# A change to a kernel

A Trainium2 kernel in raw Bass. Each change is traced through the code before it is run; then its result is given, and at the end why.

## The inputs

The reference program's inputs, by name, type and shape:

~~~text
x: float32 [2, 256, 64, 64]
L0_conv_gn_scale: float32 [256]
L0_conv_gn_bias: float32 [256]
L0_conv_w_qkv: float32 [768, 256]
L0_conv_b_qkv: float32 [768]
L0_conv_w_proj: float32 [256, 256]
L0_conv_b_proj: float32 [256]
L1_conv_bn1_g: float32 [256]
L1_conv_bn1_b: float32 [256]
L1_conv_qkv_dw: float32 [256, 1, 3, 3]
L1_conv_qkv_pw: float32 [768, 256]
L1_conv_rel_table: float32 [961, 8]
L1_conv_nq_g: float32 [8, 32]
L1_conv_nq_b: float32 [8, 32]
L1_conv_nk_g: float32 [8, 32]
L1_conv_nk_b: float32 [8, 32]
L1_conv_out_dw: float32 [256, 1, 3, 3]
L1_conv_out_pw: float32 [256, 256]
L1_conv_bn2_g: float32 [256]
L1_conv_bn2_b: float32 [256]
L1_conv_mlp_w: float32 [256, 256]
L2_conv_Wq: float32 [128, 256]
L2_conv_bq: float32 [128]
L2_conv_Wk: float32 [128, 256]
L2_conv_bk: float32 [128]
L2_conv_Wv: float32 [128, 256]
L2_conv_bv: float32 [128]
L2_conv_Wcat: float32 [1, 256]
L2_conv_Wexp: float32 [256, 128]
L2_conv_bexp: float32 [256]
L3_conv_gamma: float32 [256]
L3_conv_beta: float32 [256]
~~~

## The kernel

This version passes the check below. Parts that the changes do not touch are left out, as marked.

~~~python
from contextlib import ExitStack
import concourse.bass as bass
from concourse import mybir
F32 = mybir.dt.float32
BF16 = mybir.dt.bfloat16
U32 = mybir.dt.uint32
ALU = mybir.AluOpType
ACT = mybir.ActivationFunctionType
AX = mybir.AxisListType
ds = bass.ds
P = 128
B, C, IMG = 2, 256, 64
HW = IMG * IMG
KT = C // P
TB = 512
NTB = HW // TB
# ... lines 17 to 42 left out
PROJ_SLOTS = (5, 7)
LO_ROW = 32
PARTS = 4
CONSTS = 6
PE_NORM_SLOTS = (9, 11, 13, 15)
ACT_NORM_SLOT = 12
DVE_NORM_SLOTS = (8, 10, 12, 14, 15)
X_PIECES = 2
LAG = 2
V_LAG = 3
TAIL_AT = 1
assert max(PROJ_SLOTS) < TURN_SLOT
HEADS1, RS = 8, 16
D1 = C // HEADS1
NKEY = RS * RS
JT = NKEY // P
REP = IMG // RS
TABLE = 2 * RS - 1
# ... lines 61 to 67 stand in the diff
KV_AT = 4
EPS_BN = 1e-5
EPS_LN = 1e-6
RATIO = (IMG - 1) / (RS - 1)
PERIOD = 5
PERIOD_ROWS = int(PERIOD * RATIO)
GROUPS = RS // PERIOD
assert PERIOD_ROWS == PERIOD * RATIO and GROUPS * PERIOD + 1 == RS and GROUPS * PERIOD_ROWS + 1 == IMG
E2 = C // 2
NSEL = C // 32
EPS_L3 = 1e-5
BIAS_RUN = (RS - 1) * TABLE + RS + (P // RS) * TABLE
VEC_NAMES = {"gn_scale": KT, "gn_bias": KT, "b_qk": NH, "b_v": KT, "b_proj": KT,
             "bn1_g": KT, "bn1_b": KT, "dw1": KT * 9, "dw2": KT * 9, "nq_g": KT, "nq_b": KT, "bn2_g": KT,
             "bn2_b": KT, "bexp": KT, "bq": 1, "bk": 1, "bv": 1, "wq_c": 1, "wk_c": 1, "gamma": KT, "beta": KT}
VEC, NVEC = {}, 0
for _name, _n in VEC_NAMES.items():
    VEC[_name] = NVEC
# ... lines 86 to 90 left out
def build(nc, x, w_qkv_t, w_proj_t, vectors, w1_t, w_out_t, mlp_t, k_norm, rel_table, w2_qk, w2_v_t, w2_exp_t, out):
    ctx = ExitStack()
    with ctx:
        def sb(name, shape, dt=F32):
            return ctx.enter_context(nc.sbuf_tensor(name, shape, dt))
        def sem(name):
            return ctx.enter_context(nc.semaphore(name))
# ... lines 98 to 105 left out
        def col(name, k=0, n=1):
            return vec[:, VEC[name] + k:VEC[name] + k + n]
# ... lines 108 to 158 left out
        H = late([P, KT, PAD, PAD])
        Z = late([P, KT, HW])
# ... lines 161 to 164 left out
        diag = [late([P, KT, taps, P]) for taps in PE_TAPS]
# ... lines 166 to 168 left out
        rows_n, part_n = KT * RS * IMG, KT * (PERIOD - 1) * GROUPS * IMG
        shared = late([P, rows_n + part_n])
        rows_i = shared[:, 0:rows_n].rearrange("p (k r c) -> p k r c", k=KT, r=RS)
        part_i = shared[:, rows_n:].rearrange("p (k r c) -> p k r c", k=KT, r=PERIOD - 1)
        zi = late([P, KT, NKEY])
        z_rev = shared[:, 0:KT * NKEY].rearrange("p (k n) -> p k n", k=KT)
        kn = shared[:, KT * NKEY:KT * NKEY + JT * C].rearrange("p (j c) -> p j c", j=JT)
        k_sq = shared[:, KT * NKEY + JT * C:KT * NKEY + 2 * JT * C].rearrange("p (j c) -> p j c", j=JT)
        o_part = shared[:, 0:2 * KT * TB].rearrange("p (a k n) -> p a k n", a=2, k=KT)
        q_rs = shared[:, 2 * KT * TB:2 * KT * TB + TB]
        q_sd = shared[:, 2 * KT * TB + TB:2 * KT * TB + 2 * TB]
# ... lines 180 to 203 left out
        xsum = late([P, B, KT, NTB])
        xs = late([P, B, KT])
        v_sum = late([P, B])
        mixed = late([P, B, KT])
        s_relu = carve(2 * TB, "a", "n", a=2)
        sums3 = late([P, 2, B, KT, NTB])
        tot3 = late([P, KT, 2, B])
        junk = carve(TB)
        xt = carve(4 * C, "r", "c", r=4)
        gram_s = carve(KT * C, "k", "c", k=KT)
        gram_01 = carve(P)
        cos = carve(KT * C, "k", "c", k=KT)
        top = late([P, KT, 8])
        top_i = late([P, KT, 8], U32)
        top_f = late([P, KT, 8])
        count = late([P, C])
        pick = carve(KT * C, "k", "c", k=KT)
# ... lines 221 to 226 stand in the diff
        misc = ctx.enter_context(nc.psum_tensor("misc", [P, TB], F32))
        bank = [st[0][:, 0, :], st[0][:, 1, :], st[1][:, 0, :], st[1][:, 1, :], mx[0][:, :], mx[1][:, :],
                pvo[:, :], misc[:, :]]
        consts_ready = sem("consts_ready")
        ident_ready = sem("ident_ready")
        x_loaded = [[[sem(f"x{b}_{k}_{piece}_loaded") for piece in range(X_PIECES)] for k in range(KT)] for b in range(B)]
        weights_loaded = sem("weights_loaded")
        pool_chain = sem("pool_chain")
        dve_chain = sem("dve_chain")
        ch_mean_ready = sem("ch_mean_ready")
        group_mean_ready = sem("group_mean_ready")
        ch_spread_ready = sem("ch_spread_ready")
        group_var_ready = sem("group_var_ready")
        sd_ready = sem("sd_ready")
        affine_ready = sem("affine_ready")
        bias_ready = sem("bias_ready")
        bv_ready = sem("bv_ready")
# ... lines 244 to 271 left out
        o_copied = sem("o_copied")
        o_norm_ready = sem("o_norm_ready")
        proj_ready = sem("proj_ready")
        y_added = sem("y_added")
        layer0_done = sem("layer0_done")
        early_stats = sem("early_stats")
        weights1_loaded = sem("weights1_loaded")
        weights2_loaded = sem("weights2_loaded")
        table_loaded = sem("table_loaded")
        pool1_chain = sem("pool1_chain")
        dve1_chain = sem("dve1_chain")
        var1_ready = sem("var1_ready")
        sd1_ready = sem("sd1_ready")
        affine1_ready = sem("affine1_ready")
        border_ready = sem("border_ready")
        diag_ready = sem("diag_ready")
        wq1_ready = sem("wq1_ready")
        h_ready = sem("h_ready")
# ... lines 290 to 295 stand in the diff
        k_var_ready = sem("k_var_ready")
        k_sd_ready = sem("k_sd_ready")
        kn_ready = sem("kn_ready")
        kk_ready = sem("kk_ready")
        kvm_ready = sem("kvm_ready")
        kvc_ready = sem("kvc_ready")
        bias_part = sem("bias_part")
        bias_v_ready = sem("bias_v_ready")
        q_ready = sem("q_ready")
        q_kept = sem("q_kept")
        q_sq_ready = sem("q_sq_ready")
        q_var_part = sem("q_var_part")
        q_sd_ready = sem("q_sd_ready")
        q_rs_ready = sem("q_rs_ready")
        q_rs_spread = sem("q_rs_spread")
        q_rs_copied = sem("q_rs_copied")
        o_scaled = sem("o_scaled")
        o_ready = sem("o_ready")
        o_placed = sem("o_placed")
# ... lines 315 to 337 left out
        pick_ready = sem("pick_ready")
        pick_turned = sem("pick_turned")
        pick_t_ready = sem("pick_t_ready")
        group_sums = sem("group_sums")
        var3_ready = sem("var3_ready")
        sd3_ready = sem("sd3_ready")
        affine3_ready = sem("affine3_ready")
        out_ready = [sem(f"out_ready{k}") for k in range(KT)]
        stored = sem("stored")
        def exps(g, j):
            return g * NPAIR + (j + 1)
        def pvs(g, j):
            return g * NPAIR + (j + 1 + NBUF)
        def pool_summed(g, j):
            return g * POOL_PAIRS + (POOL_PAIRS + j + 1)
        def dve_summed(g, j):
            return g * DVE_PAIRS + (DVE_PAIRS + j + 1)
        CONSTS1 = KT * sum(PE_TAPS) + TILE_HEADS + KT + 1
# ... lines 356 to 364 stand in the diff
        @block.sync
        def _(sp):
            for b in range(B):
                for k in range(KT):
                    for piece in range(X_PIECES):
                        cols = slice(piece * HW // X_PIECES, (piece + 1) * HW // X_PIECES)
                        sp.dma_start(X[:, b, k, cols], x_t[b, :, k, cols]).then_inc(x_loaded[b][k][piece], 16)
                if b == 0:
                    sp.dma_start(vec[:, :], vectors).then_inc(weights_loaded, 16)
                    sp.dma_start(wqkv[:, :, :], w_qkv_t.rearrange("(k p) o -> p k o", p=P)).then_inc(weights_loaded, 16)
                    sp.dma_start(wproj[:, :, :], w_proj_t.rearrange("(k p) o -> p k o", p=P)).then_inc(weights_loaded, 16)
                    for half in range(2):
                        sp.dma_start(wproj2[half * DH:(half + 1) * DH, :, :],
                                     w_proj_t.rearrange("(h d) o -> d h o", d=DH)).then_inc(weights_loaded, 16)
            def load_weights():
                for dst, src in ((w1, w1_t), (w_out, w_out_t)):
                    sp.dma_start(dst[:, :, :], src.rearrange("(k p) o -> p k o", p=P)).then_inc(weights1_loaded, 16)
                sp.dma_start(k_gb[:, :, :], k_norm).then_inc(weights1_loaded, 16)
            def load_late_weights():
                sp.wait_ge(bias_part, B * KT)
                for dst, src in ((w_mlp, mlp_t), (w2v, w2_v_t)):
                    sp.dma_start(dst[:, :, :], src.rearrange("(k p) o -> p k o", p=P)).then_inc(weights2_loaded, 16)
                sp.dma_start(w2q[:, :, :], w2_qk).then_inc(weights2_loaded, 16)
                sp.dma_start(w2e[:, :], w2_exp_t).then_inc(weights2_loaded, 16)
            def load_table():
                for r in range(P // RS):
                    first = rel_table[:, r * TABLE:r * TABLE + BIAS_RUN]
                    src = bass.AP(first.tensor, first.offset, [[1, RS], [TABLE * TABLE, HEADS1], [1, BIAS_RUN]])
# ... lines 393 to 407 left out
        def _(pool):
# ... lines 409 to 426 left out
            def later_constants():
                pool.wait_ge(consts_ready, CONSTS)
                for n, name in enumerate(("dw1", "dw2")):
                    for k in range(KT):
                        for t in range(PE_TAPS[n]):
                            pool.tensor_scalar(diag[n][:, k, t, :], ident[:, :], col(name, k * 9 + t), 0.0,
                                               ALU.mult, ALU.add).then_inc(diag_ready, 1)
                pool.iota(count[:, :], pattern=[[1, C]], base=0, channel_multiplier=0,
                          allow_small_or_imprecise_dtypes=True).then_inc(diag_ready, 1)
                row0 = (NTB - 1) * TILE_HEADS
                pool.memset(var_cols[:, :], 0.0).then_inc(pool1_chain, 1)
                pool.memset(head_of[:, :], 1.0).then_inc(pool1_chain, 1)
                pool.wait_ge(pool1_chain, 2)
                for h in range(TILE_HEADS):
                    pool.tensor_copy(var_cols[:, row0 + h:row0 + h + 1], mean32[:, h * D1:h * D1 + 1])\
                        .then_inc(diag_ready, 1)
                for half in range(KT):
                    rows = head_of[half * VAR_ROWS:(half + 1) * VAR_ROWS, :]
                    pool.affine_select(out=rows, in_=rows, compare_op=ALU.is_ge, fill=0.0, base=0,
                                       pattern=[[1, NTB * P]], channel_multiplier=-D1).then_inc(pool1_chain, 1)
# ... lines 447 to 452 stand in the diff
                for j in range(1, POOL_PAIRS):
                    pool.wait_ge(exp_done, exps(g, j))
                    if j == 1:
                        pool.wait_ge(pool_total_ready, g + 1)
                        pool.tensor_tensor(acc_pool[:, :, :], prob[:, 0, :, :], prob[:, 1, :, :],
                                           ALU.add).then_inc(pool_sums, 2)
                    else:
                        pool.wait_ge(pool_sums, pool_summed(g, j - 1))
                        pool.tensor_tensor(acc_pool[:, :, :], acc_pool[:, :, :], prob[:, j % NBUF, :, :],
                                           ALU.add).then_inc(pool_sums, 1)
                pool.wait_ge(pool_sums, pool_summed(g, POOL_PAIRS - 1))
                pool.tensor_tensor(pool_total[:, :], acc_pool[:, 0, :], acc_pool[:, 1, :],
                                   ALU.add).then_inc(pool_total_ready, 1)
            for b in range(B):
                pool.wait_ge(b_out_ready, b + 1)
                pool.wait_ge(y_added, b * NH * NTB * KT + KT)
                for k in range(KT):
                    last = pool.tensor_scalar(Y[:, k, :], X[:, b, k, :], 1.0, b_out[:, k:k + 1], ALU.mult, ALU.add)
                last.then_inc(y_init, 1)
                with pool.Fori(0, NH) as h:
                    hh = h + b * NH
                    pool.wait_ge(y_added, hh * (NTB * KT) + KT)
                    pool.wait_ge(weights_loaded, 16 * 5)
                    pool.tensor_copy(wp_head[:, :], wproj2[:, ds(h, 1), :].rearrange("p a o -> p (a o)"))\
                        .then_inc(head_wp_ready, 1)
                    with pool.Fori(0, NTB) as tb:
                        sums(hh * NTB + tb)
            pool.wait_ge(layer0_done, B)
            for edge in (0, PAD - 1):
# ... lines 482 to 487 stand in the diff
                def high_parts(hh, i):
                    q, k = slice(0, DH), slice(DH, P)
                    cols = slice(i * TB, (i + 1) * TB)
                    act.wait_ge(qk_ready, hh * NTB + (i + 1))
                    for dst, half in ((q_hh[q, cols], q), (k_hl[k, cols], k)):
                        act.activation(dst, st[i // 2 % 2][half, i % 2, :], ACT.Identity,
                                       bias=b_head[half, 0:1]).then_inc(hi_done, 1)
                    act.wait_ge(hi_done, (hh * NTB + i) * PARTS + 2)
                    for dst, src in ((q_hh[k, cols], q_hh[q, cols]), (k_h1[k, cols], k_hl[k, cols])):
                        act.activation(dst, src, ACT.Copy).then_inc(hi_done, 1)
                def prepare(hh, tail):
                    if tail:
                        copy_out(hh * NTB + (-1))
                    act.wait_ge(head_w_ready, hh + 1)
                    for i in range(NTB + V_LAG):
                        if i < NTB:
                            high_parts(hh, i)
                        if i >= V_LAG:
                            i_v = i - V_LAG
                            act.wait_ge(v_ready, hh * NTB + (i_v + 1))
                            act.activation(v_sb[:, SUBS * i_v:SUBS * (i_v + 1), :],
                                           pvo[:, 0:SUBS * DH].rearrange("p (s d) -> p s d", d=DH),
                                           ACT.Copy).then_inc(v_copied, 1)
                def max_row(g, tb):
                    act.wait_ge(max_turned, g + 1)
                    act.activation(q_lm[0:LO_ROW + 1, ds(tb * TB, TB)], misc[0:LO_ROW + 1, :], ACT.Copy)\
                        .then_inc(max_row_ready, 1)
                def copy_out(g):
                    act.wait_ge(pv_done, pvs(g, NPAIR - 1))
                    act.activation(o_raw[:, :], pvo[:, :], ACT.Copy).then_inc(o_copied, 1)
                def step(g, tb, tail, turn, norm=False):
                    for j in range(NPAIR):
# ... lines 520 to 525 left out
                        act.activation(prob[:, j % NBUF, :, :], st[j % 2][:, :, :], ACT.Exp,
                                       scale=SCALE0).then_inc(exp_done, 1)
# ... lines 528 to 536 left out
                def steps(hh, norm=False):
                    max_row(hh * NTB, 0)
                    step(hh * NTB, 0, tail=False, turn=True)
                    with act.Fori(1, NTB - 1) as tb:
# ... lines 541 to 543 left out
                act.sem_inc(o_copied, 1)
                group_sd(0)
                for b in range(B):
                    prepare(b * NH, tail=b > 0)
                    with act.Fori(0, NH - 1) as h:
                        steps(h + b * NH)
                        prepare(h + (b * NH + 1), tail=True)
                    steps(b * NH + NH - 1, norm=b == 0)
                copy_out(B * NH * NTB - 1)
            def later_layers():
                def sqrt_of(dst, src, e):
                    return act.activation(dst, src, ACT.Sqrt, bias=eps[:, e:e + 1])
                def fill_h(b):
                    last = (NTB - 1, KT - 1)
                    for i in range(NTB):
                        if b > 0:
                            act.wait_ge(conv_step, conv_steps(2 * b - 1, min(i + 2, NTB)))
                            act.wait_ge(conv_part, convs(2 * b - 1, min(i + 2, NTB)))
                        for k in range(KT):
                            act.activation(H[:, k, 1 + i * ROWS:1 + (i + 1) * ROWS, 1:1 + IMG],
                                           X[:, b, k, i * TB:(i + 1) * TB].rearrange("p (r c) -> p r c", c=IMG), ACT.Identity,
                                           scale=bn[:, 2, k:k + 1], bias=bn[:, 3, k:k + 1])\
                                .then_inc(h_ready, 1 + KT if (i, k) == last else 1)
                def keys_and_queries(b):
                    act.wait_ge(conv_step, conv_steps(2 * b + 1, 0))
                    for i in range(NTB):
                        n = (b * NTB + i) * KT
                        for m in range(KT):
                            act.wait_ge(q_ready, n + m + 1)
                            q_bank = bank[i % 2 * 2 + m][:, :]
                            act.activation(H[:, m, 1 + i * ROWS:1 + (i + 1) * ROWS, 1:1 + IMG],
                                           q_bank.rearrange("p (r c) -> p r c", c=IMG), ACT.Copy).then_inc(q_kept, 1)
                            if i > 0:
                                act.wait_ge(q_var_part, n - KT + m + 1)
                            act.activation(q_sq[:, m, :], q_bank, ACT.Square).then_inc(q_sq_ready, 1)
                        if i == KV_AT:
                            for j in range(JT):
                                act.wait_ge(kv_ready, b * JT + j + 1)
                                act.activation(vv[:, j, :], bank[4 + j][:, C:2 * C], ACT.Copy).then_inc(v_got, 1)
                    act.wait_ge(k_var_ready, b + 1)
                    sqrt_of(k_st[:, 2, :, :], k_st[:, 1, :, :], 1).then_inc(k_sd_ready, 1)
                    act.wait_ge(q_var_part, (b + 1) * NTB * KT)
                    sqrt_of(q_sd[:, :], bank[7][:, :], 1).then_inc(q_sd_ready, 1)
                def outputs(b):
                    for i in range(NTB):
                        n = (b * NTB + i) * KT
                        for m in range(KT):
                            act.wait_ge(q_rs_spread, n + m + 1)
# ... lines 592 to 605 stand in the diff
                    for i in range(NTB):
                        n = b * NTB + i
                        if n >= 2:
                            act.wait_ge(mlp_ready, (n - 1) * KT)
                        for k in range(KT):
                            act.activation(relu_h[:, n % 2, k, :], X[:, b, k, i * TB:(i + 1) * TB], ACT.Relu,
                                           scale=bn[:, 2, k:k + 1], bias=bn[:, 3, k:k + 1]).then_inc(mlp_in, 1)
                def gates():
                    for n in range(B * NTB + 1):
                        if n < B * NTB:
                            act.wait_ge(gate_ready, n + 1)
                            if n >= 2:
                                act.wait_ge(x3_ready, (n - 1) * KT)
                            act.activation(s_relu[:, n % 2, :], bank[n % 2][:, :], ACT.Relu, bias=c2[:, 1:2])\
                                .then_inc(s_relu_ready, 1)
                        if n > 0:
                            b, i = (n - 1) // NTB, (n - 1) % NTB
                            for k in range(KT):
# ... lines 624 to 628 left out
                def layer23():
# ... lines 630 to 638 left out
                    for b in range(B):
                        for half in range(2):
                            xx = X[:, b, 0, half * HW // 2:(half + 1) * HW // 2]
                            act.activation(xx, xx, ACT.Identity, scale=st3[:, 4, 0, b:b + 1],
# ... lines 643 to 648 left out
        def _(dve):
            def attention_layer():
# ... lines 651 to 655 left out
                dve.sem_inc(mx_free, 2)
                dve.sem_inc(dve_sums, DVE_PAIRS)
                dve.sem_inc(y_added, KT)
# ... lines 659 to 683 left out
                def variance(b):
# ... lines 685 to 688 left out
                    dve.tensor_tensor(gn[:, 4, :], gn[:, 4, :], gn[:, 1, :], ALU.add).then_inc(ch_spread_ready, 1)
                def scale_and_shift(b):
                    dve.wait_ge(sd_ready, b + 1)
                    link(dve.reciprocal(gn[:, 5, :], gn[:, 3, :]))
                    link(dve.tensor_tensor(gn[:, 5, :], gn[:, 5, :], col("gn_scale", 0, KT), ALU.mult))
                    link(dve.tensor_tensor(gn[:, 6, :], gn[:, 2, :], gn[:, 5, :], ALU.mult))
                    dve.tensor_tensor(gn[:, 6, :], col("gn_bias", 0, KT), gn[:, 6, :], ALU.subtract)\
                        .then_inc(affine_ready, 1)
                def biases(b):
                    dve.wait_ge(bias_ready, b + 1)
                    link(dve.tensor_tensor(b_qk[:, :], misc[:, 8:8 + NH], col("b_qk", 0, NH), ALU.add))
                    dve.tensor_tensor(b_v[:, :], misc[:, 16:16 + KT], col("b_v", 0, KT), ALU.add).then_inc(bv_ready, 1)
                def out_bias(b):
                    dve.wait_ge(out_bias_ready, b + 1)
                    dve.tensor_tensor(b_out[:, :], misc[:, 24:24 + KT], col("b_proj", 0, KT), ALU.add).then_inc(b_out_ready, 1)
                    dve.wait_ge(b_out_ready, b + 1)
                def prepare(hh, h, tail, to):
                    dve.tensor_copy(b_head[:, :], b_qk[:, ds(h, 1)])
                    for k in range(KT):
                        dve.tensor_scalar(w_head[:, k, 0:2 * DH], wqkv[:, k, ds(h * (2 * DH), 2 * DH)],
                                          gn[:, 5, k:k + 1], None, ALU.mult)
                        last = dve.tensor_scalar(w_head[:, k, 2 * DH:QKV], wqkv[:, k, ds(h * DH + V_COL, DH)],
# ... lines 711 to 717 left out
                    for i in range(NTB + LAG):
# ... lines 719 to 721 left out
                        if i < NTB:
                            cols = slice(i * TB, (i + 1) * TB)
                            for dst, half, hi in ((q_lm[k, cols], q, q_hh[q, cols]), (k_hl[q, cols], k, k_hl[k, cols])):
                                dve.wait_ge(hi_done, (hh * NTB + i) * PARTS + 2)
                                dve.scalar_tensor_tensor(dst, st[i // 2 % 2][half, i % 2, :], b_head[half, 0:1], hi,
                                                         ALU.add, ALU.subtract).then_inc(lo_done, 1)
# ... lines 728 to 747 left out
                def pair_sum(g, i):
# ... lines 749 to 752 left out
                    else:
                        dve.wait_ge(dve_sums, dve_summed(g, i - 1))
                        dve.tensor_tensor(acc_dve[:, :, :], acc_dve[:, :, :], prob[:, j % NBUF, :, :],
                                          ALU.add).then_inc(dve_sums, 1)
                def all_sums(g):
                    pair_sum(g, DVE_PAIRS - 1)
                    dve.wait_ge(dve_sums, dve_summed(g, DVE_PAIRS - 1))
                    dve.tensor_tensor(total[:, :], acc_dve[:, 0, :], acc_dve[:, 1, :], ALU.add).then_inc(dve_folded, 1)
                    dve.wait_ge(dve_folded, g + 1)
                    dve.wait_ge(pool_total_ready, g + 2)
                    dve.tensor_tensor(total[:, :], total[:, :], pool_total[:, :], ALU.add).then_inc(total_ready, 1)
# ... lines 764 to 770 left out
                def add_out(g, tb, m, to):
                    dve.wait_ge(proj_ready, g * KT + (m + 1))
                    y = Y[:, m, ds(tb * TB, TB)]
                    dve.tensor_tensor(to[:, m, ds(tb * TB, TB)], misc[:, :], y, ALU.add).then_inc(y_added, 1)
# ... lines 775 to 793 left out
                def steps(hh, to, spare=None):
                    step(hh * NTB, 0, tail=False, turn=True, to=to)
                    with dve.Fori(1, NTB - 1) as tb:
# ... lines 797 to 824 left out
                def layer0_image(b):
                    dve.wait_ge(y_added, (b + 1) * NH * NTB * KT + KT)
                    dve.sem_inc(layer0_done, 1)
                    dve.wait_ge(layer0_done, b + 1)
                for b in range(B):
# ... lines 830 to 837 left out
                    with dve.Fori(0, NH - 1) as h:
                        steps(h + b * NH, Y)
                        prepare(h + (b * NH + 1), h + 1, tail=True, to=Y)
                    steps(b * NH + NH - 1, X[:, b, :, :], next_stats(b))
                tail_alone(B * NH * NTB - 1, NTB - 1, X[:, B - 1, :, :])
                layer0_image(B - 1)
            def later_layers():
# ... lines 845 to 849 left out
                def batch_stats(g, beta, n):
# ... lines 851 to 856 left out
                    for k in range(KT):
                        last = dve.bn_aggr(mv1[:, k, :], stats1[:, k, :, :, :].rearrange("p b i s -> p (b i s)"))
                    last.then_inc(var1_ready, 1)
                    dve.wait_ge(var1_ready, n)
                    dve.wait_ge(sd1_ready, n)
                    link1(dve.reciprocal(bn[:, 1, :], bn[:, 0, :]))
                    link1(dve.tensor_tensor(bn[:, 2, :], bn[:, 1, :], col(g, 0, KT), ALU.mult))
                    link1(dve.tensor_tensor(bn[:, 1, :], mv1[:, :, 0], bn[:, 2, :], ALU.mult))
                    dve.tensor_tensor(bn[:, 3, :], col(beta, 0, KT), bn[:, 1, :], ALU.subtract).then_inc(affine1_ready, 1)
                def centre_wq():
                    for k in range(KT):
                        w = w1[:, k, 0:C].rearrange("p (h d) -> p h d", d=D1)
                        link1(dve.tensor_reduce(q_mean[:, k, :], w, AX.X, ALU.add))
                        link1(dve.tensor_scalar(q_mean[:, k, :], q_mean[:, k, :], 1.0 / D1, None, ALU.mult))
                        dve.tensor_tensor(w, w, q_mean[:, k, :].unsqueeze(2).broadcast_to([P, HEADS1, D1]),
                                          ALU.subtract).then_inc(wq1_ready, 1)
                def convolve(n, name, after=None):
                    out_of = Z
# ... lines 875 to 881 stand in the diff
                                dst = out_of[:, k, ds(i * TB, TB)].rearrange("p (r c) -> p r c", c=IMG)
                                w = col(name, k * 9 + t)
                                if t == first:
                                    dve.wait_ge(conv_part, convs(n, i) + (k + 1))
                                    part = bank[k][:, :].rearrange("p (r c) -> p r c", c=IMG)
                                    dve.scalar_tensor_tensor(dst, src, w, part, ALU.mult, ALU.add)\
                                        .then_inc(conv_taken, 1)
                                else:
                                    if t == first + 1:
                                        dve.wait_ge(conv_taken, convs(n, i) + (k + 1 + KT))
# ... lines 892 to 897 stand in the diff
                    else:
                        blk(0)
                        with dve.Fori(1, NTB) as i:
                            blk(i)
                            after(i + (-1))
                        after(NTB - 1)
                def downsample(b):
                    dve.wait_ge(conv_step, conv_steps(2 * b + 1, 0))
                    if b > 0:
                        dve.wait_ge(kv_ready, b * JT)
                    weights = []
                    for r in range(1, PERIOD):
                        f = np_f32(r * RATIO - int(r * RATIO))
                        weights.append((np_f32(1.0 - f), f, int(r * RATIO)))
                    for k in range(KT):
                        src = Z[:, k, :].rearrange("p (r c) -> p r c", c=IMG)
                        dst = rows_i[:, k, :, :]
                        last = dve.tensor_copy(dst[:, 0:RS:PERIOD, :], src[:, 0:IMG:PERIOD_ROWS, :])
                        for r, (_, f, i0) in enumerate(weights):
                            tmp = part_i[:, k, r, :].rearrange("p (g c) -> p g c", c=IMG)
# ... lines 918 to 920 left out
                    for k in range(KT):
                        src = Z[:, k, :].rearrange("p (r c) -> p r c", c=IMG)
                        dst = rows_i[:, k, :, :]
                        for r, (w0, _, i0) in enumerate(weights):
                            tmp = part_i[:, k, r, :].rearrange("p (g c) -> p g c", c=IMG)
                            last = dve.scalar_tensor_tensor(
                                dst[:, r + 1:r + 2 + (GROUPS - 1) * PERIOD:PERIOD, :],
                                src[:, i0:i0 + 1 + (GROUPS - 1) * PERIOD_ROWS:PERIOD_ROWS, :], w0, tmp, ALU.mult, ALU.add)
                    link1(last)
                    for k in range(KT):
                        src = rows_i[:, k, :, :]
                        dst = zi[:, k, :].rearrange("p (r c) -> p r c", c=RS)
                        last = dve.tensor_copy(dst[:, :, 0:RS:PERIOD], src[:, :, 0:IMG:PERIOD_ROWS])
# ... lines 934 to 938 left out
                    for k in range(KT):
                        src = rows_i[:, k, :, :]
                        dst = zi[:, k, :].rearrange("p (r c) -> p r c", c=RS)
                        for r, (w0, _, i0) in enumerate(weights):
                            tmp = part_i[:, k, r, 0:RS * GROUPS].rearrange("p (r g) -> p r g", g=GROUPS)
                            last = dve.scalar_tensor_tensor(
                                dst[:, :, r + 1:r + 2 + (GROUPS - 1) * PERIOD:PERIOD],
                                src[:, :, i0:i0 + 1 + (GROUPS - 1) * PERIOD_ROWS:PERIOD_ROWS], w0, tmp, ALU.mult, ALU.add)
# ... lines 947 to 950 left out
                def keys(b):
# ... lines 952 to 957 left out
                    for j in range(JT):
                        last = dve.tensor_reduce(k_st[:, 0, j, :], per_head(bank[4 + j][:, 0:C]), AX.X, ALU.add)
# ... lines 960 to 966 left out
                    link1(dve.tensor_reduce(k_st[:, 1, :, :], k_sq[:, :, :].rearrange(heads, d=D1), AX.X, ALU.add))
# ... lines 968 to 976 left out
                    for j in range(JT):
                        last = dve.tensor_tensor(kn[:, j, :], kn[:, j, :], k_gb[:, 1, :], ALU.add)
                    last.then_inc(kn_ready, 1)
                    for m in range(KT):
                        dve.wait_ge(kk_ready, b * KT + m + 1)
                        link1(dve.tensor_tensor(kv[:, m, :], bank[6][:, m * P:(m + 1) * P], mean32[:, :], ALU.mult))
                        dve.tensor_scalar(kvg[:, m, :], kv[:, m, :], col("nq_g", m), None, ALU.mult).then_inc(kvm_ready, 1)
# ... lines 984 to 987 left out
                    for m in range(KT):
                        dve.wait_ge(bias_part, b * KT + m + 1)
                        dve.tensor_scalar(bias_v[:, m, :], bank[4 + m][:, 0:NKEY], 1.0 / D1, kv_c[:, m:m + 1],
                                          ALU.mult, ALU.add).then_inc(bias_v_ready, 1)
                    dve.wait_ge(bias_v_ready, (b + 1) * KT)
                def outputs(b):
                    for i in range(NTB):
# ... lines 995 to 1000 left out
                        for m in range(KT):
                            dve.wait_ge(o_scaled, n + m + 1)
                            for r in range(ROWS // REP):
                                cell = (i * (ROWS // REP) + r) * RS
                                row = 1 + i * ROWS + r * REP
                                last = dve.tensor_tensor(
                                    H[:, m, row:row + REP, 1:1 + IMG].rearrange("p r (a c) -> p r a c", c=REP),
                                    o_part[:, i % 2, m, r * REP * IMG:(r + 1) * REP * IMG]
                                    .rearrange("p (r a c) -> p r a c", a=RS, c=REP),
                                    bias_v[:, m, cell:cell + RS].unsqueeze(1).unsqueeze(3).broadcast_to([P, REP, RS, REP]),
                                    ALU.add)
                            last.then_inc(o_placed, 1)
                def add_attention(b):
                    def f(i):
                        n = (i + b * NTB) * KT
                        for m in range(KT):
                            dve.wait_ge(pw_ready, n + (m + 1))
                            xx = X[:, b, m, ds(i * TB, TB)]
                            dve.tensor_tensor(xx, bank[2 + m][:, :], xx, ALU.add).then_inc(x_added, 1)
# ... lines 1020 to 1025 stand in the diff
                    dve.wait_ge(weights1_loaded, 16 * 3)
                    centre_wq()
                    for b in range(B):
                        convolve(2 * b, "dw1")
                        downsample(b)
                        if b > 0:
                            dve.wait_ge(x_added, b * NTB * KT + KT)
                            for k in range(KT):
                                for i in range(NTB):
                                    dve.bn_stats(stats1[:, k, b - 1, i, :], X[:, b - 1, k, i * TB:(i + 1) * TB])\
                                        .then_inc(early_stats, 1)
                        keys(b)
                        outputs(b)
                        dve.wait_ge(o_placed, (b + 1) * NTB * KT + KT)
                        convolve(2 * b + 1, "dw2", add_attention(b))
                    dve.wait_ge(x_added, B * NTB * KT + KT)
                    batch_stats("bn2_g", "bn2_b", 2)
                def layer2_weights():
# ... lines 1044 to 1047 left out
                    dve.tensor_scalar(b2all[:, 0, :], ones[:, :], col("bq"), None, ALU.mult)
                    dve.tensor_scalar(b2all[:, 1, :], ones[:, :], col("bk"), None, ALU.mult).then_inc(l2_b, 1)
# ... lines 1050 to 1052 left out
                    dve.tensor_scalar(c2[:, 0:1], col("bv"), float(HW), None, ALU.mult).then_inc(l2_b, 1)
                    dve.wait_ge(l2_b, 2)
                def mlp(b):
                    for i in range(NTB):
                        n = b * NTB + i
                        for m in range(KT):
                            dve.wait_ge(mlp_ready, n * KT + m + 1)
                            xx = X[:, b, m, i * TB:(i + 1) * TB]
                            dve.scalar_tensor_tensor(xx, bank[4 + n % 2 * 2 + m][:, :], col("bexp", m), xx, ALU.add, ALU.add,
                                                     accum_out=xsum[:, b, m, i:i + 1]).then_inc(mlp_added, 1)
                def mixing():
                    link1(dve.tensor_reduce(xs[:, :, :], xsum[:, :, :, :], AX.X, ALU.add))
                    for k in range(KT):
                        for b in range(B):
                            last = dve.scalar_tensor_tensor(xs[:, b, k:k + 1], col("bexp", k), -float(HW),
                                                            xs[:, b, k:k + 1], ALU.mult, ALU.add)
                    last.then_inc(mix_a, 1)
                    dve.wait_ge(mix_b, 1)
                    dve.tensor_scalar(v_sum[:, :], bank[3][:, 0:B], c2[:, 0:1], None, ALU.add).then_inc(mix_a, 1)
# ... lines 1072 to 1076 left out
                def apply_gates(b):
                    for i in range(NTB):
                        n = b * NTB + i
                        dve.wait_ge(s_relu_ready, n + 1)
                        for k in range(KT):
                            xx = X[:, b, k, i * TB:(i + 1) * TB]
                            dve.scalar_tensor_tensor(xx, s_relu[:, n % 2, :], mixed[:, b, k:k + 1], xx, ALU.mult, ALU.add,
# ... lines 1084 to 1089 left out
                def layer3():
                    dve.wait_ge(x3_ready, B * NTB * KT)
                    dve.wait_ge(sq3_ready, B * NTB * KT)
                    for q in range(2):
                        for b in range(B):
                            last = dve.tensor_reduce(tot3[:, :, q, b], sums3[:, q, b, :, :], AX.X, ALU.add)
# ... lines 1096 to 1099 left out
                    for b in range(B):
# ... lines 1101 to 1109 left out
                        for m in range(KT):
# ... lines 1111 to 1113 left out
                            else:
                                last = dve.scalar_tensor_tensor(cos[:, m, :], bank[6 + m][:, 0:C], st3[:, 0, m, b:b + 1],
                                                                cos[:, m, :], ALU.mult, ALU.add)
# ... lines 1117 to 1125 left out
                    dve.wait_ge(diag_ready, CONSTS1)
# ... lines 1127 to 1133 left out
                    for n in range(1, NSEL):
                        for m in range(KT):
# ... lines 1136 to 1138 left out
                            else:
                                last = dve.scalar_tensor_tensor(pick[:, m, :], count[:, :], one, pick[:, m, :],
                                                                ALU.is_equal, ALU.add)
# ... lines 1142 to 1148 left out
                    for m in range(KT):
                        last = dve.tensor_tensor(g3[:, m, :, :].rearrange("p q b -> p (q b)"), bank[2][:, m * 4:m * 4 + 4],
                                                 tot3[:, m, :, :].rearrange("p q b -> p (q b)"), ALU.add)
# ... lines 1152 to 1159 left out
                    for k in range(KT):
                        last = dve.tensor_scalar(st3[:, 4, k, :], st3[:, 1, k, :], col("gamma", k), None, ALU.mult)
                    link1(last)
                    link1(dve.tensor_tensor(st3[:, 2, :, :], mean, st3[:, 4, :, :], ALU.mult))
                    for k in range(KT):
                        last = dve.tensor_scalar(st3[:, 5, k, :], st3[:, 2, k, :], -1.0, col("beta", k), ALU.mult, ALU.add)
                    last.then_inc(affine3_ready, 1)
                    dve.wait_ge(affine3_ready, 1)
                    for b in range(B):
                        for half in range(2):
                            xx = X[:, b, 1, half * HW // 2:(half + 1) * HW // 2]
                            dve.tensor_scalar(xx, xx, st3[:, 4, 1, b:b + 1], st3[:, 5, 1, b:b + 1],
                                              ALU.mult, ALU.add).then_inc(out_ready[1], 1)
# ... lines 1173 to 1184 left out
        def _(pe):
            def attention_layer():
                pe.wait_ge(consts_ready, CONSTS)
                pe.wait_ge(weights_loaded, 16 * 5)
                pe.sem_inc(pv_done, NBUF)
# ... lines 1190 to 1261 left out
                def unit(g, tb, u):
                    pe.wait_ge(mx_free, g * UNITS + (u + 1))
                    keys = slice(u // SUBS * TB, (u // SUBS + 1) * TB)
                    pe.matmul(mx[u % 2][:, :], q_hh[:, ds(tb * TB + u % SUBS * P, P)], k_hl[:, keys],
# ... lines 1266 to 1272 left out
                def scores(g, tb, j):
                    cols = ds(tb * TB, TB)
# ... lines 1275 to 1331 left out
                def steps(hh, norm=False):
                    pe.wait_ge(head_wp_ready, hh + 1)
                    step(hh * NTB, 0, tail=False, turn=True)
                    with pe.Fori(1, NTB - 1) as tb:
# ... lines 1336 to 1346 left out
                for b in range(B):
                    prepare(b, b * NH, tail=b > 0)
                    with pe.Fori(0, NH - 1) as h:
                        steps(h + b * NH)
                        prepare(b, h + (b * NH + 1), tail=True)
                    steps(b * NH + NH - 1, norm=b == 0)
                tail_alone(B * NH * NTB - 1)
            def later_layers():
                def taps(n, name_i, i):
                    for k in range(KT):
                        pe.wait_ge(conv_taken, convs(n, i) + (k + 1))
                        for t in range(PE_TAPS[name_i]):
                            dy, dx = TAPS[t]
                            last = pe.matmul(bank[k][:, :], diag[name_i][:, k, t, :],
                                             H[:, k, ds(i * ROWS + dy, ROWS), dx:dx + IMG],
                                             start=(t == 0), stop=(t == PE_TAPS[name_i] - 1))
                        last.then_inc(conv_part, 1)
                def queries(b):
                    pe.wait_ge(conv_step, conv_steps(2 * b + 1, 0))
                    pe.wait_ge(wq1_ready, KT)
                    pe.wait_ge(diag_ready, CONSTS1)
                    for i in range(NTB + 1):
# ... lines 1369 to 1384 left out
                        if i > 0:
                            pe.wait_ge(q_sq_ready, n)
                            first = (NTB - i) * TILE_HEADS
                            for m in range(KT):
                                last = pe.matmul(bank[7][m * VAR_ROWS:(m + 1) * VAR_ROWS, :], var_cols[:, first:first + VAR_ROWS],
                                                 q_sq[:, m, :], start=(i == 1), stop=(i == NTB))
                                last.then_inc(q_var_part, 1)
                def keys(b):
# ... lines 1393 to 1399 left out
                    for m in range(KT):
                        last = pe.matmul(bank[6][:, C + m:C + m + 1], kv[:, m, :], col("nq_b", m), start=True, stop=True)
# ... lines 1402 to 1413 left out
                def outputs(b):
                    pe.wait_ge(q_rs_ready, b + 1)
                    for i in range(NTB):
# ... lines 1417 to 1425 left out
                        for m in range(KT):
                            pe.matmul(bank[4 + i % 2 * 2 + m][:, :], kvg[:, m, :],
                                      H[:, m, 1 + i * ROWS:1 + (i + 1) * ROWS, 1:1 + IMG],
                                      start=True, stop=True).then_inc(o_ready, 1)
                def pointwise(b, i):
                    n = (i + b * NTB) * KT
                    pe.wait_ge(conv_step, conv_steps(2 * b + 1, i) + dve_steps(1))
                    for m in range(KT):
                        pe.wait_ge(x_added, n + (m + 1))
                        for k in range(KT):
                            last = pe.matmul(bank[2 + m][:, :], w_out[:, k, m * P:(m + 1) * P], Z[:, k, ds(i * TB, TB)],
                                             start=(k == 0), stop=(k == KT - 1))
                        last.then_inc(pw_ready, 1)
                def layer1():
                    pe.wait_ge(border_ready, 4)
                    pe.wait_ge(diag_ready, KT * sum(PE_TAPS))
                    for b in range(B):
                        with pe.Fori(0, NTB) as i:
                            pe.wait_ge(h_ready, i * KT + (b * (NTB + 1) + 2) * KT)
# ... lines 1445 to 1449 left out
                        pe.wait_ge(o_placed, (b + 1) * NTB * KT + KT)
                        taps(2 * b + 1, 1, 0)
                        with pe.Fori(1, NTB) as i:
# ... lines 1453 to 1455 left out
                def layer2_weights():
                    for k in range(KT):
                        pe.matmul(bank[6][:, k:k + 1], w2q[:, 0, k * P:(k + 1) * P], col("wq_c"), start=True, stop=False)
                        last = pe.matmul(bank[6][:, k:k + 1], w2q[:, 1, k * P:(k + 1) * P], col("wk_c"),
# ... lines 1460 to 1462 left out
                    pe.matmul(bank[6][:, 7:8], b2all[:, 0, :], col("wq_c"), start=True, stop=False)
                    pe.matmul(bank[6][:, 7:8], b2all[:, 1, :], col("wk_c"), start=False, stop=True)
                    for k in range(KT):
                        last = pe.matmul(bank[6][:, 8:9], u_all[:, k, :], col("bexp", k), start=(k == 0), stop=(k == KT - 1))
# ... lines 1467 to 1557 left out
def kernel(**inputs):
# ... lines 1559 to 1571 left out
    parts = {
# ... lines 1573 to 1576 left out
        "dw1": taps(g["L1_conv_qkv_dw"]), "dw2": taps(g["L1_conv_out_dw"][by_head]),
# ... lines 1578 to 1600 left out
    result = nc.dram_tensor("out_0", (B, C, IMG, IMG), F32, kind="ExternalOutput").ap()
# ... lines 1602 to 1604 left out
~~~

## The check

Each version is built for the chip and then run in the instruction-level simulator with its race detector on. The run must end, and the outputs must be finite and agree with the reference within bounds. A version can fail by a data race, a semaphore race, a deadlock, NaN or inf, wrong values, a read of memory that it has not written, or a refusal by the build. The simulator fills memory that was never written with NaN and refuses most reads of bytes that still belong to an earlier tile.

## Change 1, to the kernel above

~~~diff
--- before.py
+++ after.py
@@ -61,7 +61,8 @@
 ROWS = TB // IMG
 PAD = IMG + 2
 TAPS = [(dy, dx) for dy in range(3) for dx in range(3)]
-PE_TAPS = (4, 3)
+PE_TAPS = (3, 2)
+SIDE_TAPS = 3
 VAR_ROWS = 64
 TILE_HEADS = P // D1
 assert NTB * TILE_HEADS <= VAR_ROWS
@@ -221,6 +222,7 @@
         pick_t = carve(KT * C, "k", "c", k=KT)
         g3 = late([P, KT, 2, B])
         st3 = late([P, 6, KT, B])
+        side = shared[:, 0:SIDE_TAPS * KT * TB].rearrange("p (s k n) -> p s k n", s=SIDE_TAPS, k=KT)
         st = [ctx.enter_context(nc.psum_tensor(f"st{i}", [P, 2, TB], F32)) for i in range(2)]
         mx = [ctx.enter_context(nc.psum_tensor(f"mx{i}", [P, TB], F32)) for i in range(2)]
         pvo = ctx.enter_context(nc.psum_tensor("pvo", [P, TB], F32))
@@ -290,6 +292,8 @@
         conv_part = sem("conv_part")
         conv_taken = sem("conv_taken")
         conv_step = sem("conv_step")
+        side_made = sem("side_made")
+        side_taps = sem("side_taps")
         zi_ready = sem("zi_ready")
         kv_ready = sem("kv_ready")
         v_got = sem("v_got")
@@ -356,9 +360,11 @@
         def convs(n, i):
             return (i + n * NTB) * KT
         def dve_steps(n):
-            return KT * (len(TAPS) - PE_TAPS[n % 2] - 1)
+            return KT * (len(TAPS) - PE_TAPS[n % 2] - SIDE_TAPS)
         def conv_steps(n, i):
-            return i * dve_steps(n) + NTB * sum(dve_steps(c) for c in range(n))
+            return i * dve_steps(n) + (KT + NTB * sum(dve_steps(c) for c in range(n)))
+        def side_added(n, i):
+            return (i + n * NTB) * (KT * (SIDE_TAPS - 1))
         x_t = x.rearrange("b (k p) h w -> b p k (h w)", p=P)
         out_t = out.rearrange("b (k p) h w -> b p k (h w)", p=P)
         block = ctx.enter_context(nc.Block())
@@ -447,6 +453,15 @@
                     pool.wait_ge(pool1_chain, 3 + half)
                     pool.affine_select(out=rows, in_=rows, compare_op=ALU.is_ge, fill=0.0, base=D1 - 1,
                                        pattern=[[-1, NTB * P]], channel_multiplier=D1).then_inc(diag_ready, 1)
+            def side_sums(n):
+                with pool.Fori(0, NTB) as i:
+                    for k in range(KT):
+                        for t in range(1, SIDE_TAPS):
+                            if t > 1:
+                                pool.wait_ge(side_taps, side_added(n, i) + (k * (SIDE_TAPS - 1) + t - 1))
+                            pool.wait_ge(side_made, convs(n, i) * SIDE_TAPS + (k * SIDE_TAPS + t + 1))
+                            pool.tensor_tensor(side[:, 0, k, :], side[:, 0, k, :], side[:, t, k, :], ALU.add)\
+                                .then_inc(side_taps, 1)
             pool.sem_inc(pool_sums, POOL_PAIRS)
             pool.sem_inc(pool_total_ready, 1)
             def sums(g):
@@ -482,6 +497,10 @@
                 pool.memset(H[:, :, edge, :], 0.0).then_inc(border_ready, 1)
                 pool.memset(H[:, :, 1:1 + IMG, edge:edge + 1], 0.0).then_inc(border_ready, 1)
             later_constants()
+            pool.wait_ge(diag_ready, CONSTS1)
+            for b in range(B):
+                side_sums(2 * b)
+                side_sums(2 * b + 1)
         @block.scalar
         def _(act):
             def attention_layer():
@@ -592,14 +611,29 @@
                             if i >= 2:
                                 act.wait_ge(o_placed, n - KT + m + 1)
                             act.activation(o_part[:, i % 2, m, :], bank[m][:, :], ACT.Copy).then_inc(q_rs_copied, 1)
+                def side_products(n, name):
+                    with act.Fori(0, NTB) as i:
+                        for k in range(KT):
+                            act.wait_ge(conv_step, conv_steps(n, i) + (k + 1 - KT))
+                            for t in range(SIDE_TAPS):
+                                tap = len(TAPS) - SIDE_TAPS + t
+                                dy, dx = TAPS[tap]
+                                act.activation(side[:, t, k, :].rearrange("p (r c) -> p r c", c=IMG),
+                                               H[:, k, ds(i * ROWS + dy, ROWS), dx:dx + IMG], ACT.Copy,
+                                               scale=col(name, k * 9 + tap)).then_inc(side_made, 1)
                 def layer1():
                     act.wait_ge(var1_ready, 1)
                     sqrt_of(bn[:, 0, :], mv1[:, :, 1], 0).then_inc(sd1_ready, 1)
                     act.wait_ge(affine1_ready, 1)
                     for b in range(B):
                         fill_h(b)
+                        act.wait_ge(border_ready, 4)
+                        act.wait_ge(h_ready, (b + 1) * (NTB + 1) * KT)
+                        side_products(2 * b, "dw1")
                         keys_and_queries(b)
                         outputs(b)
+                        act.wait_ge(o_placed, (b + 1) * NTB * KT + KT)
+                        side_products(2 * b + 1, "dw2")
                     act.wait_ge(var1_ready, 2)
                     sqrt_of(bn[:, 0, :], mv1[:, :, 1], 0).then_inc(sd1_ready, 1)
                 def mlp(b):
@@ -875,7 +909,7 @@
                     def blk(i):
                         steps = conv_steps(n, i)
                         first = PE_TAPS[n % 2]
-                        for t in range(first, 9):
+                        for t in range(first, 9 - SIDE_TAPS):
                             dy, dx = TAPS[t]
                             for k in range(KT):
                                 src = H[:, k, ds(i * ROWS + dy, ROWS), dx:dx + IMG]
@@ -892,6 +926,11 @@
                                     else:
                                         dve.wait_ge(conv_step, steps + ((t - first - 2) * KT + k + 1))
                                     dve.scalar_tensor_tensor(dst, src, w, dst, ALU.mult, ALU.add).then_inc(conv_step, 1)
+                        for k in range(KT):
+                            dve.wait_ge(conv_step, steps + ((9 - SIDE_TAPS - first - 2) * KT + k + 1))
+                            dve.wait_ge(side_taps, side_added(n, i) + (k + 1) * (SIDE_TAPS - 1))
+                            dst = out_of[:, k, ds(i * TB, TB)]
+                            dve.tensor_tensor(dst, dst, side[:, 0, k, :], ALU.add).then_inc(conv_step, 1)
                     if after is None:
                         with dve.Fori(0, NTB) as i:
                             blk(i)
@@ -1020,6 +1059,7 @@
                     return f
                 def layer1():
                     dve.sem_inc(conv_taken, KT)
+                    dve.sem_inc(conv_step, KT)
                     dve.sem_inc(x_added, KT)
                     dve.sem_inc(o_placed, KT)
                     batch_stats("bn1_g", "bn1_b", 1)
~~~

### Trace

1. The diff, in order.
- `PE_TAPS` becomes `(3, 2)` and `SIDE_TAPS = 3` is new, so `diag` and `CONSTS1` shrink.
- `side` is a view of `shared[:, 0:3072]`.
- `side_made` and `side_taps` are new semaphores.
- `dve_steps` is recounted, `conv_steps` gains a base of KT, and `side_added` is new.
- Pool gets `side_sums`, called four times after `later_constants()`.
- ACT gets `side_products`, called before `keys_and_queries` and after `outputs`, with waits on `border_ready`, `h_ready` and `o_placed`.
- DVE's tap loop stops at tap 5 and adds `side[:, 0, k, :]`. `layer1` begins with `sem_inc(conv_step, KT)`.

2. Constants. KT = 2, NTB = 8, TB = 512, D1 = 32, TILE_HEADS = 4. `CONSTS1` = 2*5 + 4 + 2 + 1 = 17. The increments of `diag_ready` are 10 from diag, 1 from iota, 4 from `var_cols` and 2 from the second `affine_select`: 17. The PE's wait `KT * sum(PE_TAPS)` = 10 covers exactly the diag writes, which come first on Pool.

3. Tap coverage. Even convolutions: PE 0-2, DVE 3-5, ACT 6-8. Odd: PE 0-1, DVE 2-5, ACT 6-8. `tap = len(TAPS) - SIDE_TAPS + t` gives 6, 7, 8. Each has dy = 2, so the last trip reads H rows 56+2 to 65, and PAD = 66. All nine products appear once. The PE's start and stop flags follow `PE_TAPS`, so each accumulation group still opens and closes.

4. Does `dve_steps` count what DVE increments? Even: tap 3 increments `conv_taken`, taps 4 and 5 give 4 on `conv_step`, the side add gives 2: total 6 = 2*(9-3-3). Odd: taps 3, 4, 5 give 6, plus 2: 8 = 2*(9-2-3). The added wait `steps + ((9 - SIDE_TAPS - first - 2) * KT + k + 1)` is steps+2+k+1 for even, which is tap 5's increment for that k, and steps+4+k+1 for odd, also tap 5. The older wait at tap 5 of an even convolution is steps+k+1, which is tap 4. The base KT is supplied once by `dve.sem_inc(conv_step, KT)`, so all sums agree.

5. Can ACT overwrite `side` before its readers finish? Its wait is `conv_steps(n, i) + (k + 1 - KT)`. At n=0, i=0 the targets are 1 and 2, met by the initial 2. At i=1 they are 7 and 8: the first block ends at 8, and its side adds for k=0 and k=1 are increments 7 and 8. At i=7 they are 43 and 44, again the side adds of block 6. At n=1, i=0: `conv_steps(1,0)` = 50, targets 49 and 50, the last side adds of convolution 0. DVE's add follows `side_taps`, which follows Pool's reads of planes 1 and 2, so the whole chain is released together.

6. Pool's counts. For k=0, t=1 it waits `side_made` >= base+2, covering planes 0 and 1; t=2 waits base+3. For k=1 the targets are base+5 and base+6. ACT makes six increments per trip, and base = `convs(n,i)*3` = 6 per block. The t=2 add reads Pool's own sum behind `side_taps` >= `side_added` + k*2 + 1. DVE waits for `side_added` + 2 or + 4, the second Pool add for that k. At n=3, i=7 the final targets are 192 and 128, equal to the totals made. Each semaphore has one incrementing engine, so no foreign increment can meet these waits.

7. Is the aliasing of `shared` ordered? It holds 2048 + 1536 = 3584 columns, so 3072 fit. In convolution 2b the next user is `downsample`, on DVE after all side adds; ACT's writes and Pool's reads are ordered before it through `side_taps`. Before convolution 2b+1, `side` covers `o_part`, `q_rs` and `q_sd`. ACT waits for all `o_placed`, so DVE is done with `o_part`. ACT has also waited on each `q_rs_spread`; the lines that produce it are left out, but as named these are the PE's reads of `q_rs`. DVE's making of `q_rs` from `q_sd` comes before `q_rs_ready`. `kn`, `k_sq` and `z_rev` lie inside the `o_part` range, which ACT already rewrites in `outputs`. Between convolutions 2b+1 and 2b+2 nothing printed touches `shared`. Where `late` places it is left out.

8. Does ACT read a ready H? `fill_h` increments 16 + 2 = 18 per image, and the new wait is (b+1)*9*2, that is 18 and 36. The border needs 4 increments, which Pool makes before `later_constants`. In odd convolutions `o_placed` = 18 or 34 includes the initial 2, so DVE's writes of H are complete. Afterwards ACT's own `fill_h` rewrites H, and its waits `conv_steps(2b-1, ...)` moved with the function.

9. Could the side chain close a cycle? For each block ACT needs only the previous block's DVE add, Pool needs ACT, DVE needs Pool and the PE. In odd convolutions DVE calls `after(i-1)` once `blk(i)` is done, needing the PE's `pointwise`, whose wait is `conv_steps(2*b+1, i) + dve_steps(1)`, the end of block i including the side add. ACT needs nothing from `pointwise` there. On image 1, `fill_h` can finish because convolution 1's blocks no longer wait on ACT once `side_products(1)` has issued. Pool has finished layer 0 by then, since its `layer0_done` wait precedes.

10. Are the operands legal? Pool's `tensor_tensor` uses SBUF only, as the Trainium skill's GPSIMD page requires; each core reads its own partitions, and every dependence has a wait. ACT's Copy takes a `[P, 1]` scale; the Trainium skill's ScalarE page allows scale as a per-partition pointer and bias as an immediate. Shapes are [128, 8, 64] on both sides. `vec` reached ACT's view through DVE's `affine1_ready`, whose input includes `col(...)`. DVE's add has two SBUF inputs starting at partition 0, so the same quadrant. No space is added.

11. Forecast. The riskiest new access is ACT's early write into `side`, over bytes shared with layer-1 temporaries and with Pool's and DVE's previous block. The per-k `conv_step` wait closes the reuse from block to block, and `o_placed` closes the entry after `outputs`. Counts, coverage and order agree on every printed line. What remains is hidden placement by `late`, and whether the builder takes a Copy with a pointer scale. The version is expected to pass.

Verdict before the run: it passes the check (chance of passing: 84 in 100).

### Result

The version passed the check.

## Why change 1 passed

A near version failed with a data race:

~~~text
RaceCondition: Serialization hazard (Pool instruction with Q7 core 0 reading SBUF partitions 64-79 then Pool instruction with Q7 core 4 reading SBUF partitions 64-79): the earlier instruction is Pool instruction #821 and engine Pool is only synchronized with Pool instructions through #820 when the current instruction issues; two Q7 cores both reading, or both writing, the same 16 SBUF partitions at the same time can corrupt data and hang the Pool engine (seen on trn2 hardware). Make the Pool engine wait for the earlier instruction's completion before it issues the current one.
Earlier instruction:
[cut]
~~~

From that version to this one:

~~~diff
--- before.py
+++ after.py
@@ -498,4 +498,5 @@
                 pool.memset(H[:, :, 1:1 + IMG, edge:edge + 1], 0.0).then_inc(border_ready, 1)
             later_constants()
+            pool.wait_ge(diag_ready, CONSTS1)
             for b in range(B):
                 side_sums(2 * b)
~~~

The weak point is the seam on Pool between `later_constants()` and the first side sum. The last `affine_select` works on `head_of[half * VAR_ROWS:(half + 1) * VAR_ROWS, :]`, which for `half` = 1 starts at partition 64, so Q7 core 0 reads partitions 64-79. The first `pool.tensor_tensor(side[:, 0, k, :], ...)` starts at partition 0, so core 4 reads those partitions.

The buffers differ and no data passes between them, yet the message's rule forbids two cores reading the same 16 partitions at once. The Trainium skill's GPSIMD page agrees that consecutive Pool instructions are no barrier between cores.

`pool.wait_ge(side_made, ...)` does not help: ACT's first products wait on `conv_step`, `border_ready` and `h_ready`, none of which follows that select. Inside the loop, `pool.wait_ge(pool1_chain, 3 + half)` reaches 4 and covers only the first select of that half, which fits "only synchronized ... through #820"; #821 is then likely the second select, since the message's listing is cut.

That second select raises `diag_ready` to 10 + 1 + 4 + 2 = 17 = `CONSTS1`. The added `pool.wait_ge(diag_ready, CONSTS1)`, the only line that differs, therefore waits for it. In the kernel before the change, Pool had nothing after `later_constants()`.

On a chip. No chip run of this version is shown, and a pass in the simulator leaves that open.

The trace in hindsight. The forecast was right, but its reasons miss the deciding wait: step 1 leaves `pool.wait_ge(diag_ready, CONSTS1)` out of its list, and step 11 names ACT's writes into `side` as the riskiest access. Step 2 counted the 17 increments but tied none of them to the Pool seam, and step 10 treated Pool's adds as data dependences without looking at the preceding `affine_select`. Step 7 rested on left-out producers of `q_rs_spread` and on the names of buffers. The pass settles in the simulator step 11's two doubts, the hidden placement by `late` and a Copy with a pointer scale.

To carry over. When new Pool work follows a Pool instruction whose operand starts at another partition, map the Q7 cores from each start partition and look for a wait on the earlier instruction's completion, even if the two share no buffer.
